# Pairwise feature interaction and five-layer MLP over 2048 samples

A Trainium2 kernel in raw Bass, and a series of changes to it. Each change is traced through the code, then its result is given.

The kernel computes 27×27 Gram matrices per sample, selects the distinct pairs, joins them to the dense features and runs five dense layers on four chunks of 512 samples. Weights and activations are split into high and low float32r parts, and each product of the two is three matmuls accumulated in PSUM. The first chunk's Grams run as 16 plain slices before the chunk loop; later chunks' Grams are cut into 32 halves that `plan` places between the matmul steps of the chunk in front. The sync engine issues the loads, the scalar engine evacuates PSUM and applies the ReLUs, the vector engine makes low parts and pair sums, and the tensor engine does the matmuls and transposes. Hand-counted semaphores order every buffer; `w0raw`, `w2raw`, `w3raw` and `xpad` share bytes with buffers that replace them.

## The inputs

The reference program's inputs, by name, type and shape:

~~~text
r_bottom_output: float32 [2048, 27, 128]
L0_rec_W0: float32 [1024, 480]
L0_rec_b0: float32 [1024]
L0_rec_W1: float32 [1024, 1024]
L0_rec_b1: float32 [1024]
L0_rec_W2: float32 [512, 1024]
L0_rec_b2: float32 [512]
L0_rec_W3: float32 [256, 512]
L0_rec_b3: float32 [256]
L0_rec_W4: float32 [1, 256]
L0_rec_b4: float32 [1]
~~~

## The kernel

This version passes the check below.

~~~python
import numpy as np
import concourse.bass as bass
from concourse import mybir
from contextlib import ExitStack
BATCH, INPUTS, EMB = 2048, 27, 128
SIZES = [1024, 1024, 512, 256]
P = 128
CHUNK = 512
CHUNKS = BATCH // CHUNK
SUB = 128
SUBS = CHUNK // SUB
GROUP = 4
QUAD = P // GROUP
SLICE_GROUPS = 8
HALF_GROUPS = SLICE_GROUPS // 2
SCOLS = SLICE_GROUPS * GROUP * INPUTS
EVEN = INPUTS + INPUTS % 2
GCOLS = GROUP * EVEN
USED = (GROUP - 1) * QUAD + INPUTS
BANK = 512
SLICES_SUB = SUB // (GROUP * SLICE_GROUPS)
SLICES = SUBS * SLICES_SUB
HALVES = 2 * SLICES
SQUARES = ((1, 12), (2, 6), (4, 3))
CORNERS = (8, 3)
ENDS = INPUTS - 25
DIAG = QUAD + 1
PAIR_SLOTS = sum(n * side * side for n, side in SQUARES + (CORNERS,)) + INPUTS * ENDS
PAIR_OPS = len(SQUARES) + 2
PAIR_TILES = 3
PAIRS_TILE = PAIR_SLOTS // PAIR_TILES
assert PAIR_SLOTS == PAIR_TILES * PAIRS_TILE and PAIRS_TILE < P
KT0 = 1 + PAIR_TILES
ZERO_ROW = PAIRS_TILE
XSLOTS = 4
KT1, KT2, KT3 = SIZES[0] // P, SIZES[1] // P, SIZES[2] // P
MT0, MT1, MT2, MT3 = (s // P for s in SIZES)
TILES = MT0 + MT1 + MT2 + MT3
LOAD = 1024
W0_LOADS = KT0
W2_LOADS = KT2 * SIZES[2] // LOAD
assert SIZES[0] == KT1 * P == KT3 * SIZES[3] == LOAD and MT1 % 2 == 0 and SLICES % XSLOTS == 0
def slot_pairs():
    slots = []
    for n, side in SQUARES:
        slots += [(2 * side * b + i, 2 * side * b + side + 1 + j)
                  for b in range(n) for i in range(side) for j in range(side)]
    n, side = CORNERS
    slots += [(side * b + i, side * b + 1 + j) for b in range(n) for i in range(side) for j in range(side)]
    slots += [(i, INPUTS - ENDS + j) for i in range(INPUTS) for j in range(ENDS)]
    return slots
def pair_features():
    rows = np.full((KT0, P), -1)
    rows[0] = np.arange(EMB)
    seen = set()
    for n, (i, j) in enumerate(slot_pairs()):
        lo, hi = min(i, j), max(i, j)
        if lo < hi and (lo, hi) not in seen:
            seen.add((lo, hi))
            rows[1 + n // PAIRS_TILE, n % PAIRS_TILE] = EMB + hi * (hi - 1) // 2 + lo
    assert len(seen) == INPUTS * (INPUTS - 1) // 2
    rows[KT0 - 1, ZERO_ROW] = EMB + INPUTS * (INPUTS - 1) // 2
    return rows
def rec_program(nc, x_t, x0_t, w0, w1, w2, w3, w4, biases, b4, out):
    f32, f32r = mybir.dt.float32, mybir.dt.float32r
    ALU = mybir.AluOpType
    ACT = mybir.ActivationFunctionType
    ctx = ExitStack()
    with ctx:
        def sb(name, shape, dt=f32):
            return ctx.enter_context(nc.sbuf_tensor(name, shape, dt))
        def sem(name):
            return ctx.enter_context(nc.semaphore(name))
        with nc.sbuf_tensor("w0raw", [P, KT0, SIZES[0]], f32) as w0raw, \
                nc.sbuf_tensor("w2raw", [P, KT2 * SIZES[2]], f32) as w2raw, \
                nc.sbuf_tensor("w3raw", [P, KT3 * SIZES[3]], f32) as w3raw:
            pass
        w0l, w2l = sb("w0l", [P, KT0, SIZES[0]], f32r), sb("w2l", [P, KT2 * SIZES[2]], f32r)
        w3l = sb("w3l", [P, KT3 * SIZES[3]], f32r)
        w0h, w2h = sb("w0h", [P, KT0, SIZES[0]], f32r), sb("w2h", [P, KT2 * SIZES[2]], f32r)
        w3h = sb("w3h", [P, KT3 * SIZES[3]], f32r)
        w1s = sb("w1s", [P, 2, 2, KT1 * P], f32r)
        w1_parts = nc.dram_tensor("w1_parts", [MT1, P, 2, KT1 * P], f32, kind="Internal").ap()
        w4raw = sb("w4raw", [P, MT3, 1])
        w4s = sb("w4s", [P, MT3, 2], f32r)
        stage = sb("stage", [P, 2, LOAD])
        bias = sb("bias", [P, MT0 + MT1 + MT2 + MT3])
        bias4 = sb("bias4", [P, 1])
        ident = sb("ident", [P, P])
        xraw = sb("xraw", [P, XSLOTS, SCOLS])
        with nc.sbuf_tensor("xpad", [P, 2 * XSLOTS, SLICE_GROUPS * GROUP, QUAD], f32) as xpad:
            pass
        xs = sb("xs", [P, XSLOTS, 2, SLICE_GROUPS * GROUP, QUAD], f32r)
        x0raw = sb("x0raw", [P, CHUNK])
        grams2 = sb("grams2", [P, 2, SLICE_GROUPS, 2, INPUTS])
        grams = sb("grams", [P, SUB // GROUP, INPUTS])
        turned = sb("turned", [P, INPUTS, QUAD])
        pairs = sb("pairs", [P, PAIR_TILES * PAIRS_TILE])
        featH, featL = sb("featH", [P, KT0, CHUNK], f32r), sb("featL", [P, KT0, CHUNK], f32r)
        h1h, h1l = sb("h1h", [P, MT0, CHUNK], f32r), sb("h1l", [P, MT0, CHUNK], f32r)
        h2h, h2l = sb("h2h", [P, 2, CHUNK], f32r), sb("h2l", [P, 2, CHUNK], f32r)
        act_out = sb("act_out", [P, 2, CHUNK])
        y = stage[0:1, :, :].rearrange("o a b -> o (a b)")
        H3 = MT0 - MT2
        work = ctx.enter_context(nc.psum_tensor("work", [P, 2, BANK], f32))
        acc = ctx.enter_context(nc.psum_tensor("acc", [P, 4, BANK], f32))
        gps = ctx.enter_context(nc.psum_tensor("gps", [P, 2, BANK], f32))
        small_in = sem("small_in")
        w0_in = [sem(f"w0_in{n}") for n in range(W0_LOADS)]
        w2_in, w3_in = [sem(f"w2_in{n}") for n in range(W2_LOADS)], sem("w3_in")
        w_in = [sem(f"w_in{i}") for i in range(2)]
        x_in = [sem(f"x_in{i}") for i in range(XSLOTS)]
        x0_in = sem("x0_in")
        ident_zero, ident_done, zero_done = sem("ident_zero"), sem("ident_done"), sem("zero_done")
        table_in = sem("table_in")
        xpads_zero, pads_done = sem("xpads_zero"), sem("pads_done")
        w0_hi, w0_done = sem("w0_hi"), sem("w0_done")
        w1_hi, w1_done = sem("w1_hi"), sem("w1_done")
        w2_hi, w2_done = sem("w2_hi"), sem("w2_done")
        w3_hi, w3_done = sem("w3_hi"), sem("w3_done")
        w1_kept = [sem(f"w1_kept{i}") for i in range(2)]
        w1_in = [sem(f"w1_in{i}") for i in range(2)]
        w4_hi, w4_done = sem("w4_hi"), sem("w4_done")
        xpad_done = sem("xpad_done")
        xh_done, xl_done = sem("xh_done"), sem("xl_done")
        gram_done, grams_out, half_sums = sem("gram_done"), sem("grams_out"), sem("half_sums")
        turned_done, pairs_done = sem("turned_done"), sem("pairs_done")
        pairs_t, pairs_hi, pairs_lo = sem("pairs_t"), sem("pairs_hi"), sem("pairs_lo")
        dense_hi, dense_done = sem("dense_hi"), sem("dense_done")
        left_done, left_relu = sem("left_done"), sem("left_relu")
        left_hi, left_split = sem("left_hi"), sem("left_split")
        tile_done, relu_done = sem("tile_done"), sem("relu_done")
        hi_done, split_done = sem("hi_done"), sem("split_done")
        logits_done, y_done, out_done = sem("logits_done"), sem("y_done"), sem("out_done")
        def ge(eng, s, value):
            if not (isinstance(value, int) and value <= 0):
                eng.wait_ge(s, value)
        def at_first(c):
            return isinstance(c, int) and c == 0
        def by_sample(buf, p):
            return buf[:, p % XSLOTS, :].rearrange("p (b n) -> p b n", n=INPUTS)
        def w0_piece(buf, n):
            width = SIZES[0] // W0_LOADS
            return buf[:, :, n * width:(n + 1) * width]
        def w2_part(buf, n):
            return buf[:, n * LOAD:(n + 1) * LOAD]
        def parts(g, p):
            return SLICES * (g - 1) + p + 1
        def kept(m):
            return 16 * (m // 2 + 1)
        def refilled(c, m):
            return 16 * (MT1 // 2 * (c - 1) + m // 2 + 1)
        EARLY = 2
        def nth(c, layer, m, more=True):
            if layer == 0 and m < EARLY:
                return m if at_first(c) else TILES * c + (m - EARLY if m == 0 else m)
            first = {0: 0, 1: MT0, 2: MT0 + MT1, 3: MT0 + MT1 + MT2 + (1 if more else 0)}
            return TILES * c + first[layer] + m
        def slot(layer, m, more=True):
            return nth(0, layer, m, more) % 2 if (layer, m) != (0, 1) else 1
        L0_STEPS = KT0 * (MT0 - EARLY)
        L1_STEPS = KT1 * MT1
        STEPS = L0_STEPS + L1_STEPS + MT2 * KT2
        TURN_BEHIND = 10
        def plan(starts, gap, last):
            half_at, turn_at, step = {}, {}, None
            for h in range(HALVES):
                step = starts[h] if h < len(starts) else step + 3
                sub, behind = divmod(h - 1 - TURN_BEHIND, 2 * SLICES_SUB)
                if behind == 0 and sub >= 0:
                    turn_at[step] = sub
                    step += gap
                half_at[step] = h
            turn_at[last] = SUBS - 1
            assert sorted(turn_at.values()) == list(range(SUBS)) and max(half_at) < last < STEPS
            return half_at, turn_at
        plans = [plan([2, 6, 10, 14, 19], 2, STEPS - 3)] + [plan([1], 3, STEPS - 6)] * (CHUNKS - 2) + [({}, {})]
        def before(c, step):
            half_at, turn_at = plans[c]
            return (sum(x < step for x in half_at), sum(x < step for x in turn_at))
        LEFT, RIGHT = slice(0, CHUNK // 2), slice(CHUNK // 2, CHUNK)
        SMALL_AFTER = 9
        W0_AFTER = [6, 8, 10, 12]
        W0_HI_AFTER = [6, 8, 10, 12]
        W4_AT = 12
        WARM = 15
        TRANSPOSE_AT = SLICES_SUB + 3
        LAST_TURN = 4
        def columns(c):
            return RIGHT if at_first(c) else slice(0, CHUNK)
        AHEAD = XSLOTS - 1
        def loads_at(m):
            return range(2 * m + 2 * XSLOTS + 2, min(2 * m + 2 * XSLOTS + 4, SLICES))
        def pair_bank(first):
            return acc[:, 2, :] if first else gps[:, 0, :]
        def first_banks(p):
            banks = gps[:, :, :], acc[:, 0:2, :], work[:, :, :]
            return banks[p % 3]
        def banks_used(p):
            return p - 3
        def first_grams(s):
            return grams2[:, :, :, :, :].rearrange("p a g t n -> p (a g t) n") if s % 2 else grams[:, :, :]
        block = ctx.enter_context(nc.Block())
        W1_AT = {38: 2, 50: 3, 62: 4, 74: 5, 86: 6, 98: 7}
        W2_AT = {34: 0, 54: 1, 78: 2, 102: 3}
        W3_AT = 106
        assert all(L0_STEPS + KT1 + (KT1 + MT2) * (m - 2) < at < L0_STEPS + KT1 + (KT1 + MT2) * (m - 1) - MT2
                   for at, m in W1_AT.items())
        def interleave(c, on_half, on_turn, on_tile, after_tile, on_step=lambda step: None):
            half_at, turn_at = plans[c]
            step = 0
            def passed(steps):
                nonlocal step
                for step in range(step, step + steps):
                    if step in half_at:
                        on_half(half_at[step])
                    if step in turn_at:
                        on_turn(turn_at[step])
                    on_step(step)
                step += 1
            for m in range(EARLY, MT0):
                passed(KT0)
                on_tile(0, m)
            for m in range(MT1):
                passed(KT1)
                on_tile(1, m)
                if m:
                    passed(MT2)
                after_tile(m)
            passed(MT2)
        @block.sync
        def _(sp):
            def load_x(g, p):
                n = SLICES * g + p
                if isinstance(g, int) and n < SLICES + XSLOTS:
                    ge(sp, xpad_done, n - XSLOTS + 1)
                elif p < XSLOTS:
                    sp.wait_ge(gram_done, 2 * (n - XSLOTS + 1))
                else:
                    sp.wait_ge(xl_done, parts(g, p - XSLOTS))
                sp.dma_start(xraw[:, p % XSLOTS, :], x_t[n, :, :]).then_inc(x_in[p % XSLOTS], 16)
            def load_x0(g):
                ge(sp, dense_done, g)
                sp.dma_start(x0raw[:, :], x0_t[g, :, :]).then_inc(x0_in, 16)
            def load_w1(m):
                if m >= 2:
                    sp.wait_ge(w1_done, m - 1)
                sp.dma_start(stage[:, m % 2, :], w1[m, :, :]).then_inc(w_in[m % 2], 16)
            def keep_w1(m):
                sp.wait_ge(w1_done, m + 1)
                sp.dma_start(w1_parts[m, :, :, :], w1s[:, m % 2, :, :].bitcast(f32)).then_inc(w1_kept[m % 2], 16)
            def refill_w1(c, m):
                sp.wait_ge(w1_kept[m % 2], kept(m))
                sp.wait_ge(tile_done, nth(c, 1, m - 2) + 1 if m >= 2 else nth(c - 1, 1, MT1 - 2 + m) + 1)
                sp.dma_start(w1s[:, m % 2, :, :].bitcast(f32), w1_parts[m, :, :, :]).then_inc(w1_in[m % 2], 16)
            for p in range(SLICES):
                load_x(0, p)
                if p == SMALL_AFTER:
                    sp.dma_start(bias[:, :], biases).then_inc(small_in, 16)
                    sp.dma_start(w4raw[:, :, :], w4).then_inc(small_in, 16)
                    sp.dma_start(bias4[:, :], b4.to_broadcast([P, 1])).then_inc(small_in, 16)
                if p in W0_AFTER:
                    n = W0_AFTER.index(p)
                    sp.dma_start(w0_piece(w0raw, n), w0_piece(w0.rearrange("k p m -> p k m"), n)).then_inc(w0_in[n], 16)
                if p == W0_AFTER[0] + 1:
                    load_x0(0)
            for p in range(2):
                load_x(1, p)
            for m in range(2):
                load_w1(m)
            for p in range(2, XSLOTS):
                load_x(1, p)
            for n in range(W2_LOADS):
                sp.dma_start(w2_part(w2raw, n), w2[n, :, :]).then_inc(w2_in[n], 16)
            sp.dma_start(w3raw[:, :], w3).then_inc(w3_in, 16)
            load_x0(1)
            def body(c):
                more, later = c + 1 < CHUNKS, c + 2 < CHUNKS
                for m in range(2 if c else 0):
                    refill_w1(c, m)
                if c == 0:
                    x_before_keep = {0: (4, 5), 1: (6, 7, 8), 2: (9, 10), 3: (11, 12), 4: (13, 14), 5: (15,)}
                elif more:
                    for p in range(XSLOTS, 2 * XSLOTS + 2):
                        load_x(c + 1, p)
                for m in range(MT1):
                    if c == 0:
                        for p in x_before_keep.get(m, ()):
                            load_x(c + 1, p)
                        keep_w1(m)
                        if m + 2 < MT1:
                            load_w1(m + 2)
                    else:
                        if m + 2 < MT1:
                            refill_w1(c, m + 2)
                        for p in loads_at(m) if more else []:
                            load_x(c + 1, p)
                    if later and m == 3:
                        load_x0(c + 2)
                if later:
                    for p in range(XSLOTS):
                        load_x(c + 2, p)
            for c in range(CHUNKS):
                body(c)
            sp.wait_ge(y_done, CHUNKS)
            sp.dma_start(out.rearrange("(o p) t -> o (p t)", o=1), y[:, :]).then_inc(out_done, 16)
            sp.wait_ge(out_done, 16)
        @block.gpsimd
        def _(pool):
            pool.memset(ident[:, :], 0.0).then_inc(ident_zero, 1)
            pool.wait_ge(ident_zero, 1)
            pool.affine_select(out=ident[:, :], in_=ident[:, :], compare_op=ALU.not_equal, fill=1.0, base=0,
                               pattern=[[-1, P]], channel_multiplier=1).then_inc(ident_done, 1)
        @block.scalar
        def _(act):
            def grams_from_psum(g, h):
                n = HALVES * g + h
                act.wait_ge(gram_done, n + 1)
                if h % 2 == 0 and h >= 4:
                    act.wait_ge(half_sums, SLICES * (g - 1) + h // 2 - 1)
                at = h % 2 * HALF_GROUPS
                for q in range(GROUP):
                    rows = slice(q * QUAD, min((q + 1) * QUAD, USED))
                    src = gps[rows].rearrange("p b (g w) -> p (b g) w", w=2 * P)[:, :, 0:2 * GCOLS]
                    src = src.rearrange("p g (t c) -> p g t c", c=GCOLS)
                    last = act.activation(grams2[rows, h // 2 % 2, at:at + HALF_GROUPS, :, :],
                                          src[:, :, :, q * EVEN:q * EVEN + INPUTS], ACT.Copy)
                last.then_inc(grams_out, 1)
            def first_from_psum(p):
                act.wait_ge(gram_done, 2 * (p + 1))
                s = p // SLICES_SUB
                if p % SLICES_SUB == 0:
                    ge(act, turned_done, s - 1)
                at = p % SLICES_SUB * SLICE_GROUPS
                for q in range(GROUP):
                    rows = slice(q * QUAD, (q + 1) * QUAD)
                    src = first_banks(p)[rows, :, 0:HALF_GROUPS * GROUP * INPUTS]
                    src = src.rearrange("p b (g c) -> p b g c", c=GROUP * INPUTS)
                    dst = first_grams(s)[rows, at:at + SLICE_GROUPS, :].rearrange("p (b g) n -> p b g n", b=2)
                    last = act.activation(dst, src[:, :, :, q * INPUTS:(q + 1) * INPUTS], ACT.Copy)
                last.then_inc(grams_out, 2)
            def pairs_hi_part(g, s, first=False):
                act.wait_ge(pairs_t, SUBS * g + s + 1)
                dst = featH[0:PAIRS_TILE, 1:KT0, s * SUB:(s + 1) * SUB]
                src = pair_bank(first)[0:PAIRS_TILE, 0:PAIR_TILES * SUB].rearrange("p (t b) -> p t b", b=SUB)
                act.activation(dst, src, ACT.Copy).then_inc(pairs_hi, 1)
            def relu(c, layer, m, bank, more=True):
                n, row = nth(c, layer, m, more), [0, MT0, MT0 + MT1, MT0 + MT1 + MT2][layer] + m
                act.wait_ge(tile_done, n + 1)
                ge(act, split_done, n - 1)
                cols = columns(c) if layer == 0 else slice(0, CHUNK)
                act.activation(act_out[:, slot(layer, m, more), cols], bank[:, cols], ACT.Relu,
                               bias=bias[:, row:row + 1]).then_inc(relu_done, 1)
            def relu_left(m):
                act.wait_ge(left_done, m + 1)
                ge(act, left_split, m - 1)
                act.activation(act_out[:, m % 2, LEFT], work[:, m % 2, LEFT], ACT.Relu, bias=bias[:, m:m + 1])\
                   .then_inc(left_relu, 1)
            def w0_hi_part(n):
                act.wait_ge(w0_in[n], 16)
                act.activation(w0_piece(w0h, n), w0_piece(w0raw, n), ACT.Copy).then_inc(w0_hi, 1)
            def w2_hi_part(n):
                act.wait_ge(w2_in[n], 16)
                act.activation(w2_part(w2h, n), w2_part(w2raw, n), ACT.Copy).then_inc(w2_hi, 1)
            def w3_hi_part():
                act.wait_ge(w3_in, 16)
                act.activation(w3h[:, :], w3raw[:, :], ACT.Copy).then_inc(w3_hi, 1)
            def w1_hi_part(m):
                act.wait_ge(w_in[m % 2], kept(m))
                if m >= 2:
                    act.wait_ge(tile_done, nth(0, 1, m - 2) + 1)
                    act.wait_ge(w1_kept[m % 2], kept(m - 2))
                act.activation(w1s[:, m % 2, 0, :], stage[:, m % 2, :], ACT.Copy).then_inc(w1_hi, 1)
            act.wait_ge(ident_done, 1)
            act.activation(act_out[:, 0, 0:1], ident[:, 0:1], ACT.Copy).then_inc(table_in, 1)
            act.wait_ge(table_in, 1)
            act.wait_ge(zero_done, 2)
            for p in range(SLICES):
                first_from_psum(p)
                if p >= TRANSPOSE_AT and (p - TRANSPOSE_AT) % SLICES_SUB == 0:
                    pairs_hi_part(0, (p - TRANSPOSE_AT) // SLICES_SUB, True)
                if p in W0_HI_AFTER:
                    w0_hi_part(W0_HI_AFTER.index(p))
                if p == W4_AT:
                    act.wait_ge(small_in, 48)
                    act.activation(w4s[:, :, 0:1], w4raw[:, :, :], ACT.Copy).then_inc(w4_hi, 1)
            for m in range(MT0):
                if m == LAST_TURN:
                    pairs_hi_part(0, SUBS - 1, True)
                relu_left(m)
                if m in (3, 5):
                    w1_hi_part(m // 2 - 1)
            def body(c, more):
                def on_half(h):
                    if more:
                        grams_from_psum(c + 1, h)
                def on_turn(s):
                    if more:
                        pairs_hi_part(c + 1, s)
                def on_tile(layer, m):
                    relu(c, layer, m, work[:, m % 2, :])
                def after_tile(m):
                    pass
                def on_step(step):
                    if c == 0 and step in W1_AT:
                        w1_hi_part(W1_AT[step])
                    if c == 0 and step in W2_AT:
                        w2_hi_part(W2_AT[step])
                    if c == 0 and step == W3_AT:
                        w3_hi_part()
                interleave(c, on_half, on_turn, on_tile, after_tile, on_step)
                for m in range(MT2):
                    relu(c, 2, m, acc[:, m, :])
                if more:
                    relu(c + 1, 0, 0, work[:, 0, :])
                for m in range(MT3):
                    relu(c, 3, m, acc[:, m, :], more)
                if more:
                    relu(c + 1, 0, 1, work[:, 1, :])
            for m in range(EARLY):
                relu(0, 0, m, work[:, m, :])
            for c in range(CHUNKS):
                body(c, c + 1 < CHUNKS)
        @block.vector
        def _(dve):
            for i in range(XSLOTS):
                dve.memset(xpad[:, 2 * i:2 * i + 2, :, INPUTS:], 0.0).then_inc(xpads_zero, 1)
            def input_parts(g, p):
                n = SLICES * g + p
                hi, lo = xs[:, p % XSLOTS, 0, :, 0:INPUTS], xs[:, p % XSLOTS, 1, :, 0:INPUTS]
                dve.wait_ge(x_in[p % XSLOTS], 16 * (SLICES // XSLOTS * g + p // XSLOTS + 1))
                ge(dve, gram_done, 2 * (n - XSLOTS + 1))
                dve.tensor_copy(hi, by_sample(xraw, p)).then_inc(xh_done, 1)
                dve.wait_ge(xh_done, parts(g, p))
                dve.tensor_tensor(lo, by_sample(xraw, p), hi.bitcast(f32), ALU.subtract).then_inc(xl_done, 1)
            def dense_parts(g):
                dve.wait_ge(x0_in, 16 * (g + 1))
                dve.tensor_copy(featH[:, 0, :], x0raw[:, :]).then_inc(dense_hi, 1)
                dve.wait_ge(dense_hi, g + 1)
                dve.tensor_tensor(featL[:, 0, :], x0raw[:, :], featH[:, 0, :].bitcast(f32), ALU.subtract)\
                   .then_inc(dense_done, 1)
            def half_sum(g, p):
                n = SLICES * g + p
                dve.wait_ge(grams_out, 2 * (n + 1))
                ge(dve, turned_done, SUBS * g + p // SLICES_SUB)
                at = p % SLICES_SUB * SLICE_GROUPS
                dve.scalar_tensor_tensor(out=grams[0:USED, at:at + SLICE_GROUPS, :],
                                         in0=grams2[0:USED, p % 2, :, 0, :], scalar=0.5,
                                         in1=grams2[0:USED, p % 2, :, 1, :], op0=ALU.mult, op1=ALU.add)\
                   .then_inc(half_sums, 1)
            def rectangles():
                v = turned[:, 0, 0:1]
                def both(at, col, blocks, apart, rows, cols):
                    size = blocks * rows * cols
                    dst = pairs[:, at:at + size].rearrange("p (b i j) -> p b i j", i=rows, j=cols)
                    direct = bass.AP(v.tensor, v.offset + col,
                                     [v.ap[0], (apart * DIAG, blocks), (QUAD, rows), (1, cols)])
                    across = bass.AP(v.tensor, v.offset + col * QUAD,
                                     [v.ap[0], (apart * DIAG, blocks), (1, rows), (QUAD, cols)])
                    return dst, direct, across
                at = 0
                for n, side in SQUARES:
                    yield both(at, side + 1, n, 2 * side, side, side)
                    at += n * side * side
                n, side = CORNERS
                yield both(at, 1, n, side, side, side)
                at += n * side * side
                yield both(at, INPUTS - ENDS, 1, 0, INPUTS, ENDS)
            def first_pairs(s):
                dve.wait_ge(grams_out, 2 * SLICES_SUB * (s + 1))
                ge(dve, pairs_done, PAIR_OPS * s)
                dve.transpose(turned[:, :, :], first_grams(s).rearrange("p g m -> p m g")).then_inc(turned_done, 1)
                dve.wait_ge(turned_done, s + 1)
                ge(dve, pairs_t, s)
                for dst, one, _ in rectangles():
                    dve.tensor_copy(dst, one).then_inc(pairs_done, 1)
            def pair_products(g, s):
                n = SUBS * g + s
                dve.wait_ge(half_sums, SLICES_SUB * (n + 1 - SUBS))
                dve.wait_ge(pairs_done, PAIR_OPS * n)
                dve.transpose(turned[:, :, :], grams[:, :, :].rearrange("p g m -> p m g")).then_inc(turned_done, 1)
                dve.wait_ge(turned_done, n + 1)
                dve.wait_ge(pairs_t, n)
                for dst, one, other in rectangles():
                    dve.tensor_tensor(dst, one, other, ALU.add).then_inc(pairs_done, 1)
            def half_point(g, h):
                p = h // 2
                if h % 2 == 0:
                    ahead = AHEAD if g > 1 else AHEAD - 1
                    if p + ahead < SLICES:
                        input_parts(g, p + ahead)
                else:
                    half_sum(g, p)
                    if p % SLICES_SUB == SLICES_SUB - 1:
                        pair_products(g, p // SLICES_SUB)
            def pairs_lo_part(g, s, first=False):
                dve.wait_ge(pairs_hi, SUBS * g + s + 1)
                at = slice(s * SUB, (s + 1) * SUB)
                src = pair_bank(first)[0:PAIRS_TILE, 0:PAIR_TILES * SUB].rearrange("p (t b) -> p t b", b=SUB)
                dve.tensor_tensor(featL[0:PAIRS_TILE, 1:KT0, at], src, featH[0:PAIRS_TILE, 1:KT0, at].bitcast(f32),
                                  ALU.subtract).then_inc(pairs_lo, 1)
            def split(c, layer, m, hi, lo, more=True):
                n, cols = nth(c, layer, m, more), columns(c) if layer == 0 else slice(0, CHUNK)
                full, hi, lo = act_out[:, slot(layer, m, more), cols], hi[:, cols], lo[:, cols]
                dve.wait_ge(relu_done, n + 1)
                dve.tensor_copy(hi, full).then_inc(hi_done, 1)
                dve.wait_ge(hi_done, n + 1)
                dve.tensor_tensor(lo, full, hi.bitcast(f32), ALU.subtract).then_inc(split_done, 1)
            def answers(c):
                dve.wait_ge(logits_done, c + 1)
                dst = y[:, :].rearrange("o (p t) -> o t p", t=CHUNKS * SUBS)[:, c * SUBS:(c + 1) * SUBS, :]
                dve.tensor_scalar(dst, acc[0:1, 3, :].rearrange("o (s p) -> o s p", p=SUB), bias4[0:1, 0:1], None,
                                  ALU.add).then_inc(y_done, 1)
            def split_left(m):
                full, hi, lo = act_out[:, m % 2, LEFT], h1h[:, m, LEFT], h1l[:, m, LEFT]
                dve.wait_ge(left_relu, m + 1)
                dve.tensor_copy(hi, full).then_inc(left_hi, 1)
                dve.wait_ge(left_hi, m + 1)
                dve.tensor_tensor(lo, full, hi.bitcast(f32), ALU.subtract).then_inc(left_split, 1)
            def w0_lo_part(n):
                dve.wait_ge(w0_hi, n + 1)
                dve.tensor_tensor(w0_piece(w0l, n), w0_piece(w0raw, n), w0_piece(w0h, n).bitcast(f32),
                                  ALU.subtract).then_inc(w0_done, 1)
            def w1_lo_part(m):
                dve.wait_ge(w1_hi, m + 1)
                dve.tensor_tensor(w1s[:, m % 2, 1, :], stage[:, m % 2, :], w1s[:, m % 2, 0, :].bitcast(f32),
                                  ALU.subtract).then_inc(w1_done, 1)
            def w2_lo_part(n):
                dve.wait_ge(w2_hi, n + 1)
                dve.tensor_tensor(w2_part(w2l, n), w2_part(w2raw, n), w2_part(w2h, n).bitcast(f32), ALU.subtract)\
                   .then_inc(w2_done, 1)
            def w3_lo_part():
                dve.wait_ge(w3_hi, 1)
                dve.tensor_tensor(w3l[:, :], w3raw[:, :], w3h[:, :].bitcast(f32), ALU.subtract).then_inc(w3_done, 1)
            def zero_pads(i):
                dve.wait_ge(gram_done, 2 * (SLICES - 2 * (XSLOTS - 1 - i)))
                dve.memset(xs[:, i, :, :, INPUTS:].bitcast(f32), 0.0).then_inc(pads_done, 1)
            def pad_input(p):
                dve.wait_ge(x_in[p % XSLOTS], 16 * (p // XSLOTS + 1))
                ge(dve, gram_done, 2 * (p - 2 * XSLOTS + 1))
                dve.tensor_copy(xpad[:, p % (2 * XSLOTS), :, 0:INPUTS], by_sample(xraw, p)).then_inc(xpad_done, 1)
            dve.memset(featH[:, KT0 - 1, :].bitcast(f32), 0.0).then_inc(zero_done, 1)
            dve.memset(featL[:, KT0 - 1, :].bitcast(f32), 0.0).then_inc(zero_done, 1)
            dve.wait_ge(zero_done, 2)
            dve.wait_ge(xpads_zero, XSLOTS)
            for p in range(8):
                pad_input(p)
            first_pairs(0)
            for p in range(8, 10):
                pad_input(p)
            pad_input(10)
            pairs_lo_part(0, 0, True)
            w0_lo_part(0)
            pad_input(11)
            first_pairs(1)
            pad_input(12)
            w0_lo_part(1)
            dense_parts(0)
            pad_input(13)
            pairs_lo_part(0, 1, True)
            pad_input(14)
            w0_lo_part(2)
            pad_input(15)
            first_pairs(2)
            w0_lo_part(3)
            dve.wait_ge(w4_hi, 1)
            dve.tensor_tensor(w4s[:, :, 1:2], w4raw[:, :, :], w4s[:, :, 0:1].bitcast(f32), ALU.subtract)\
               .then_inc(w4_done, 1)
            zero_pads(0)
            input_parts(1, 0)
            pairs_lo_part(0, 2, True)
            first_pairs(3)
            split_left(0)
            split_left(1)
            zero_pads(1)
            input_parts(1, 1)
            split_left(2)
            split_left(3)
            pairs_lo_part(0, 3, True)
            split_left(4)
            split_left(5)
            w1_lo_part(0)
            split_left(6)
            split_left(7)
            for i in range(2, XSLOTS):
                zero_pads(i)
            def body(c, more):
                def on_half(h):
                    if more:
                        half_point(c + 1, h)
                def on_turn(s):
                    if more:
                        pairs_lo_part(c + 1, s)
                def on_tile(layer, m):
                    if layer == 0:
                        split(c, 0, m, h1h[:, m, :], h1l[:, m, :])
                        if c and m == EARLY + 1:
                            answers(c - 1)
                        if c == 0 and m == MT0 - 1:
                            w1_lo_part(1)
                    else:
                        split(c, 1, m, h2h[:, m % 2, :], h2l[:, m % 2, :])
                def after_tile(m):
                    if more and m == 2:
                        dense_parts(c + 1)
                def on_step(step):
                    if c == 0 and step in W1_AT:
                        w1_lo_part(W1_AT[step])
                    if c == 0 and step in W2_AT:
                        w2_lo_part(W2_AT[step])
                    if c == 0 and step == W3_AT:
                        w3_lo_part()
                interleave(c, on_half, on_turn, on_tile, after_tile, on_step)
                for m in range(MT2):
                    split(c, 2, m, h1h[:, H3 + m, :], h1l[:, H3 + m, :])
                if more:
                    split(c + 1, 0, 0, h1h[:, 0, :], h1l[:, 0, :])
                later = c + 2 < CHUNKS
                if later:
                    input_parts(c + 2, 0)
                for m in range(MT3):
                    split(c, 3, m, h2h[:, m, :], h2l[:, m, :], more)
                if later:
                    input_parts(c + 2, 1)
                if more:
                    split(c + 1, 0, 1, h1h[:, 1, :], h1l[:, 1, :])
                if later:
                    input_parts(c + 2, 2)
                if not more:
                    answers(c)
            for m in range(EARLY):
                split(0, 0, m, h1h[:, m, :], h1l[:, m, :])
            for c in range(CHUNKS):
                body(c, c + 1 < CHUNKS)
        @block.tensor
        def _(pe):
            def product(dst, wh, wl, ah, al, start, stop):
                pe.matmul(dst, wl, ah, start=start, stop=False)
                pe.matmul(dst, wh, ah, start=False, stop=False)
                return pe.matmul(dst, wh, al, start=False, stop=stop)
            def first_gram(p):
                pe.wait_ge(xpad_done, p + 1)
                ge(pe, grams_out, 2 * (banks_used(p) + 1))
                for k in range(SLICE_GROUPS):
                    four = xpad[:, p % (2 * XSLOTS), k * GROUP:(k + 1) * GROUP, :]
                    at = k % HALF_GROUPS * GROUP * INPUTS
                    last = pe.matmul(first_banks(p)[:, k // HALF_GROUPS, at:at + GROUP * INPUTS],
                                     four.rearrange("p b n -> p (b n)"), four[:, :, 0:INPUTS], start=True, stop=True)
                last.then_inc(gram_done, 2)
            def gram_half(g, h, turned_before):
                n, p = HALVES * g + h, h // 2
                pe.wait_ge(xl_done, parts(g, p))
                pe.wait_ge(grams_out, n)
                pe.wait_ge(pairs_lo, SUBS * g + turned_before)
                for j in range(HALF_GROUPS):
                    k = h % 2 * HALF_GROUPS + j
                    four = slice(k * GROUP, (k + 1) * GROUP)
                    last = pe.matmul(gps[0:USED, j // 2, j % 2 * 2 * P:j % 2 * 2 * P + 2 * GCOLS],
                                     xs[:, p % XSLOTS, 0, four, :].rearrange("p b n -> p (b n)")[:, 0:USED],
                                     xs[:, p % XSLOTS, :, four, 0:EVEN], start=True, stop=True)
                last.then_inc(gram_done, 1)
            def transpose_pairs(g, s, halves_before, first=False):
                pe.wait_ge(pairs_done, PAIR_OPS * (SUBS * g + s + 1))
                if first:
                    ge(pe, pairs_lo, s)
                else:
                    pe.wait_ge(grams_out, HALVES * g + halves_before)
                for t in range(PAIR_TILES):
                    last = pe.transpose(pair_bank(first)[0:PAIRS_TILE, t * SUB:(t + 1) * SUB],
                                        pairs[:, t * PAIRS_TILE:(t + 1) * PAIRS_TILE], ident[:, :])
                last.then_inc(pairs_t, 1)
            def layer0_products(m, samples, after_step=lambda: None):
                cols = slice(m * P, (m + 1) * P)
                for k in range(KT0):
                    rows = slice(0, P if k == 0 else PAIRS_TILE if k < KT0 - 1 else ZERO_ROW + 1)
                    last = product(work[:, m % 2, samples], w0h[rows, k, cols], w0l[rows, k, cols],
                                   featH[rows, k, samples], featL[rows, k, samples], k == 0, k == KT0 - 1)
                    if k < KT0 - 1:
                        after_step()
                return last
            def layer0_left(m):
                if m == 0:
                    pe.wait_ge(grams_out, 2 * (SLICES - 1))
                    pe.wait_ge(dense_done, 1)
                    pe.wait_ge(pairs_lo, SUBS // 2)
                if m % (MT0 // W0_LOADS) == 0:
                    pe.wait_ge(w0_done, m // (MT0 // W0_LOADS) + 1)
                ge(pe, left_relu, m - 1)
                layer0_products(m, LEFT).then_inc(left_done, 1)
            def layer0(c, m, after_step=lambda: None):
                if m == 0:
                    pe.wait_ge(dense_done, c + 1)
                    pe.wait_ge(pairs_lo, SUBS * (c + 1))
                if at_first(c) and m < EARLY:
                    pe.wait_ge(left_relu, MT0 - 1 + m)
                if m >= EARLY:
                    pe.wait_ge(relu_done, nth(c, 0, m) - 1)
                layer0_products(m, columns(c), after_step).then_inc(tile_done, 1)
            def layer1(c, m, k):
                if k == 0:
                    if at_first(c):
                        pe.wait_ge(w1_done, m + 1)
                    else:
                        pe.wait_ge(w1_in[m % 2], refilled(c, m))
                    pe.wait_ge(relu_done, nth(c, 1, m) - 1)
                if m == 0 and at_first(c):
                    pe.wait_ge(left_split, k + 1)
                if m == 0:
                    pe.wait_ge(split_done, nth(c, 0, max(k, EARLY)) + (k >= EARLY))
                cols = slice(k * P, (k + 1) * P)
                last = product(work[:, m % 2, :], w1s[:, m % 2, 0, cols], w1s[:, m % 2, 1, cols],
                               h1h[:, k, :], h1l[:, k, :], k == 0, k == KT1 - 1)
                if k == KT1 - 1:
                    last.then_inc(tile_done, 1)
            def layer2(c, k, after_step):
                pe.wait_ge(split_done, nth(c, 1, k) + 1)
                if c == 0 and k % 2 == 0:
                    pe.wait_ge(w2_done, k // 2 + 1)
                for m in range(MT2):
                    cols = slice(k * SIZES[2] + m * P, k * SIZES[2] + (m + 1) * P)
                    last = product(acc[:, m, :], w2h[:, cols], w2l[:, cols], h2h[:, k % 2, :], h2l[:, k % 2, :],
                                   k == 0, k == KT2 - 1)
                    if k == KT2 - 1:
                        last.then_inc(tile_done, 1)
                    after_step()
            def layer3(c, m):
                for k in range(KT3):
                    if m == 0:
                        pe.wait_ge(split_done, nth(c, 2, k) + 1)
                    cols = slice(k * SIZES[3] + m * P, k * SIZES[3] + (m + 1) * P)
                    last = product(acc[:, m, :], w3h[:, cols], w3l[:, cols], h1h[:, H3 + k, :], h1l[:, H3 + k, :],
                                   k == 0, k == KT3 - 1)
                last.then_inc(tile_done, 1)
            def layer4(c, more):
                pe.wait_ge(w4_done, 1)
                for k in range(MT3):
                    n, whole = nth(c, 3, k, more), acc[0:1, 3, :]
                    pe.wait_ge(hi_done, n + 1)
                    pe.matmul(whole, w4s[:, k, 1:2], h2h[:, k, :], start=k == 0, stop=False)
                    pe.matmul(whole, w4s[:, k, 0:1], h2h[:, k, :], start=False, stop=False)
                    pe.wait_ge(split_done, n + 1)
                    last = pe.matmul(whole, w4s[:, k, 0:1], h2l[:, k, :], start=False, stop=k == MT3 - 1)
                last.then_inc(logits_done, 1)
            pe.wait_ge(ident_done, 1)
            for _ in range(WARM):
                pe.transpose(acc[:, 3, 0:P], ident[:, :], ident[:, :])
            for p in range(SLICES):
                first_gram(p)
                if p >= TRANSPOSE_AT and (p - TRANSPOSE_AT) % SLICES_SUB == 0:
                    transpose_pairs(0, (p - TRANSPOSE_AT) // SLICES_SUB, 0, True)
            for m in range(MT0):
                if m == LAST_TURN:
                    transpose_pairs(0, SUBS - 1, 0, True)
                layer0_left(m)
            for m in range(EARLY):
                layer0(0, m)
            def body(c, more):
                half_at, turn_at = plans[c]
                step = 0
                def after_step():
                    nonlocal step
                    if more and step in half_at:
                        gram_half(c + 1, half_at[step], before(c, step)[1])
                    if more and step in turn_at:
                        transpose_pairs(c + 1, turn_at[step], before(c, step)[0])
                    step += 1
                if c == 0:
                    pe.wait_ge(pads_done, XSLOTS)
                for m in range(EARLY, MT0):
                    layer0(c, m, after_step)
                    after_step()
                    if c and m == EARLY:
                        layer4(c - 1, True)
                for m in range(MT1):
                    for k in range(KT1):
                        layer1(c, m, k)
                        after_step()
                    if m:
                        layer2(c, m - 1, after_step)
                layer2(c, KT2 - 1, after_step)
                if more:
                    layer0(c + 1, 0)
                if c == 0:
                    pe.wait_ge(w3_done, 1)
                for m in range(MT3):
                    layer3(c, m)
                if more:
                    layer0(c + 1, 1)
                else:
                    layer4(c, False)
            for c in range(CHUNKS):
                body(c, c + 1 < CHUNKS)
def kernel(**inputs):
    import concourse.bacc as _bacc
    from concourse.bass_utils import run_bass_kernel_spmd as _run
    x = np.ascontiguousarray(inputs["r_bottom_output"])
    W = [np.ascontiguousarray(inputs[f"L0_rec_W{i}"]) for i in range(5)]
    b = [np.ascontiguousarray(inputs[f"L0_rec_b{i}"]) for i in range(5)]
    xs = x.reshape(GROUP, QUAD, CHUNKS * SUBS, INPUTS, EMB)
    x_t = xs.transpose(2, 1, 0, 3, 4).reshape(CHUNKS * SLICES, SLICE_GROUPS * GROUP * INPUTS, EMB).transpose(0, 2, 1)
    x0_t = x[:, 0, :].reshape(P, CHUNKS, SUBS, EMB).transpose(1, 3, 2, 0).reshape(CHUNKS, EMB, CHUNK)
    rows = pair_features()
    w0 = np.zeros((KT0, P, SIZES[0]), W[0].dtype)
    w0[rows >= 0] = W[0].T[rows[rows >= 0]]
    w1 = W[1].reshape(MT1, P, KT1, P).transpose(0, 3, 2, 1).reshape(MT1, P, KT1 * P)
    w2 = W[2].T.reshape(KT2, P, SIZES[2]).transpose(1, 0, 2).reshape(P, W2_LOADS, LOAD).transpose(1, 0, 2)
    w3 = W[3].T.reshape(KT3, P, SIZES[3]).transpose(1, 0, 2).reshape(P, KT3 * SIZES[3])
    w4 = W[4].reshape(MT3, P, 1).transpose(1, 0, 2)
    biases = np.concatenate([v.reshape(-1, P) for v in b[:4]]).T
    nc = _bacc.Bacc("TRN2", target_bir_lowering=False, num_devices=1, dynamic_dma_scratch_size=1024)
    arrays = {}
    def given(name, a):
        arrays[name] = np.ascontiguousarray(a)
        return nc.dram_tensor(name, arrays[name].shape, mybir.dt.from_np(a.dtype), kind="ExternalInput").ap()
    args = [given("x_t", x_t), given("x0_t", x0_t), given("w0_t", w0), given("w1_t", w1), given("w2_t", w2),
            given("w3_t", w3), given("w4_t", w4), given("biases", biases), given("b4", b[4].reshape(1, 1))]
    out = nc.dram_tensor("out_0", (BATCH, 1), mybir.dt.float32, kind="ExternalOutput").ap()
    rec_program(nc, *args, out.rearrange("(p t) a -> p (t a)", p=P))
    r = _run(nc, [arrays], core_ids=[0])
    return r.results[0]["out_0"]
~~~

## The check

Each version is built for the chip and then run in the instruction-level simulator with its race detector on. The run must end, and the outputs must be finite and agree with the reference within bounds. A version can fail by a data race (a PSUM bank conflict among them), a semaphore race, a deadlock, NaN or inf, wrong values, a read of memory that it has not written, or a refusal by the build. The simulator fills memory that was never written with NaN and refuses most reads of bytes that still belong to an earlier tile.

## Change 1, to the kernel above

~~~diff
--- before.py
+++ after.py
@@ -174,17 +174,17 @@
             turn_at[last] = SUBS - 1
             assert sorted(turn_at.values()) == list(range(SUBS)) and max(half_at) < last < STEPS
             return half_at, turn_at
-        plans = [plan([2, 6, 10, 14, 19], 2, STEPS - 3)] + [plan([1], 3, STEPS - 6)] * (CHUNKS - 2) + [({}, {})]
+        plans = [plan([3, 8, 13, 18, 23], 2, STEPS - 2)] + [plan([1], 3, STEPS - 6)] * (CHUNKS - 2) + [({}, {})]
         def before(c, step):
             half_at, turn_at = plans[c]
             return (sum(x < step for x in half_at), sum(x < step for x in turn_at))
         LEFT, RIGHT = slice(0, CHUNK // 2), slice(CHUNK // 2, CHUNK)
         SMALL_AFTER = 9
-        W0_AFTER = [6, 8, 10, 12]
-        W0_HI_AFTER = [6, 8, 10, 12]
+        W0_AFTER = [5, 7, 8, 10]
+        W0_HI_AFTER = [4, 7, 9, 11]
         W4_AT = 12
         WARM = 15
-        TRANSPOSE_AT = SLICES_SUB + 3
+        TRANSPOSE_AT = SLICES_SUB + 2
         LAST_TURN = 4
         def columns(c):
             return RIGHT if at_first(c) else slice(0, CHUNK)
@@ -548,14 +548,14 @@
             first_pairs(0)
             for p in range(8, 10):
                 pad_input(p)
+            w0_lo_part(0)
             pad_input(10)
             pairs_lo_part(0, 0, True)
-            w0_lo_part(0)
             pad_input(11)
             first_pairs(1)
             pad_input(12)
+            dense_parts(0)
             w0_lo_part(1)
-            dense_parts(0)
             pad_input(13)
             pairs_lo_part(0, 1, True)
             pad_input(14)
~~~

The change respaces the first chunk's plan, moves the W0 loads and hi parts, runs the first transposes one slice earlier, and reorders vector work. Two things are to be checked: whether each `w0_in` load that `w0_hi_part` awaits can be issued before the scalar engine moves on, and whether `pairs_done` for `transpose_pairs` after `first_gram(6)` needs nothing the tensor engine issues later.

`load_x(0, p)` waits `xpad_done` for p - 3, and the W0 loads now follow slices 5, 7, 8 and 10, so the last of them needs `xpad_done` 7. `pad_input(0)` to `pad_input(7)` come right after the memsets on the vector engine and wait only on `x_in`, because `2 * (p - 2 * XSLOTS + 1)` is not positive up to p = 7. `load_x0(0)` waits for nothing. All four loads are therefore issued even while the scalar engine stands still, and `w0_hi_part` after slices 4, 7, 9 and 11 ends each wait.

After `first_gram(6)`, `transpose_pairs(0, 0, 0, True)` waits for `pairs_done` 5. Those five copies belong to `first_pairs(0)`, which follows `pad_input(7)` and waits for `grams_out` 8. `first_from_psum(0)` to `first_from_psum(3)` add 2 each and need `gram_done` 8, raised by `first_gram(3)`, already issued. The next two turns follow slices 10 and 14 and need `grams_out` 16 and 24, met by slices 7 and 11. The transposes write `acc[:, 2, :]`, a bank outside `first_banks`. Nothing awaited is issued later by the tensor engine. `w0_lo_part(0)`, now ahead of `pad_input(10)`, needs only `w0_hi` 1, raised after slice 4. The respaced plan puts the halves at steps 3 to 110 and the turns at 44, 70, 96 and 118 in one table that the scalar, vector and tensor engines read; `pair_products(1, 1)` at step 58 needs `pairs_t` 5 from step 44, and the last turn comes after half 31.

Verdict: it passes the check.

Result: the version passed the check.

## Change 2, to the kernel above

~~~diff
--- before.py
+++ after.py
@@ -174,7 +174,7 @@
             turn_at[last] = SUBS - 1
             assert sorted(turn_at.values()) == list(range(SUBS)) and max(half_at) < last < STEPS
             return half_at, turn_at
-        plans = [plan([2, 6, 10, 14, 19], 2, STEPS - 3)] + [plan([1], 3, STEPS - 6)] * (CHUNKS - 2) + [({}, {})]
+        plans = [plan([3, 8, 13, 18, 23], 2, STEPS - 2)] + [plan([1], 3, STEPS - 6)] * (CHUNKS - 2) + [({}, {})]
         def before(c, step):
             half_at, turn_at = plans[c]
             return (sum(x < step for x in half_at), sum(x < step for x in turn_at))
@@ -548,14 +548,14 @@
             first_pairs(0)
             for p in range(8, 10):
                 pad_input(p)
+            w0_lo_part(0)
             pad_input(10)
             pairs_lo_part(0, 0, True)
-            w0_lo_part(0)
             pad_input(11)
             first_pairs(1)
             pad_input(12)
+            dense_parts(0)
             w0_lo_part(1)
-            dense_parts(0)
             pad_input(13)
             pairs_lo_part(0, 1, True)
             pad_input(14)
~~~

The change respaces the first chunk's plan, with its last turn at `STEPS - 2`, and moves `w0_lo_part(0)` and `dense_parts(0)` earlier on the vector engine. Two things are to be checked: whether `w0_hi` reaches 1 without `pad_input(10)` or `pairs_lo_part(0, 0, True)`, and whether all engines meet the respaced halves and turns in an order that leaves no circular wait.

`w0_hi_part(0)` follows `first_from_psum(6)` on the scalar engine, which needs `gram_done` 14. `first_gram(6)` needs `xpad_done` 7 and `grams_out` 8, and `w0_in[0]` is loaded behind `load_x(0, 6)`, which needs `xpad_done` 3. Pads 0 to 9 all precede the moved `w0_lo_part(0)`, and the scalar engine's first `pairs_hi_part` comes only after slice 7. So `w0_hi` reaches 1 without slice 10 or any low pair part. `dense_parts(0)` needs only `x0_in` 16 and its own `dense_hi`.

The plan puts halves 0 to 4 at steps 3, 8, 13, 18 and 23, half 10 at 41, half 31 at 110, and turns at 44, 70, 96 and 118. The scalar, vector and tensor engines read the same table. `gram_half(1, h)` waits for `grams_out` 32 + h, raised by the half in front; slice q's `xl_done` comes at half 2q - 4 or in the preamble. `pair_products(1, 1)` at step 58 needs `pairs_t` 5, raised at 44. `load_w1(3)` queues behind `load_x(1, 8)`, which needs `xl_done` 5 from step 23, well ahead of its use at 50. Every wait points backward.

Verdict: it passes the check.

Result: the version passed the check.

## Change 3, to the kernel above

~~~diff
--- before.py
+++ after.py
@@ -582,7 +582,8 @@
             w1_lo_part(0)
             split_left(6)
             split_left(7)
-            for i in range(2, XSLOTS):
+            half_point(1, 0)
+            for i in range(1, XSLOTS):
                 zero_pads(i)
             def body(c, more):
                 def on_half(h):
@@ -601,7 +602,7 @@
                     else:
                         split(c, 1, m, h2h[:, m % 2, :], h2l[:, m % 2, :])
                 def after_tile(m):
-                    if more and m == 2:
+                    if more and c and m == 2:
                         dense_parts(c + 1)
                 def on_step(step):
                     if c == 0 and step in W1_AT:
~~~

The change calls `half_point(1, 0)` before the chunk loop, starts the following `zero_pads` loop at 1, and limits the `dense_parts` call in `after_tile` to nonzero `c`. Two things are to be checked: whether `input_parts(1, 2)` runs exactly once, so that `xl_done` counts protect `xraw`, and whether `dense_done` reaches 2 for `layer0(1, 0)` and `load_x0(2)`.

`half_point(1, 0)` takes the even branch with `ahead` 2 and calls `input_parts(1, 2)`. Chunk 0's plan still holds half 0 at step 2, so `on_half(0)` calls it again. After `input_parts(1, 0)` and `input_parts(1, 1)`, the added call lifts `xl_done` to 3, which is what `load_x(1, 6)` waits for. The chunk-loop items queued ahead of that load need `xl_done` 1 and 2 and `w1_done` 1, all given before the chunk loop.

That load overwrites `xraw` slot 6 % 4 = 2 and carries `x_in[2]` from 80 to 96. The `tensor_copy` of the second `input_parts(1, 2)` waits only for `x_in[2]` 80 and `gram_done` 30, both already reached, and reads slot 2. No wait orders the read against the load, so slice 6 can land under a read meant for slice 2: a data race.

`dense_done` fails too. With `c` zero, `dense_parts(1)` never runs, the count stays 1, and `load_x0(2)` and `layer0(1, 0)` wait for 2. Those stand at `m == 3` and at the end of chunk 0, so the race at step 2 is met first.

Verdict: it fails with a data race.

Result: the version failed with a data race.

~~~text
RaceCondition: Single-core race (core 0)
READ(xraw) without proper synchronization with prior op WRITE(xraw) that updates x_in2 to 96, but this READ only waited on x_in2 >= 80. The prior op is SDMA packets on HWDGE queue of SP (qSPDynamicHW) engines 0,1,2,3,4,5,6,7,8,9,10,11,12,13,14,15 (#40 on engine 0).
Prior Instruction I-114 :  SP DMACopy wait:S[xl_done]>=3 out=[dt.float32@xraw_set+1728:[[3456, 128], [1, 864]]] in=[dt.float32@x_t_set+2433024:[[864, 128], [1, 864]]] queue=qSPDynamicHW mode=Copy oob_is_err=True cce_op=AluOpType.bypass single_packet=False ant_dge_precooked=True  update:S[x_in2]+=16
Current Instruction I-1460 : DVE TensorCopy wait:S[gram_done]>=30 out=[dt.float32r@xs_set+4096:[[8192, 128], [32, 32], [1, 27]]] in=[dt.float32@xraw_set+1728:[[3456, 128], [1, 864]]]  update:S[xh_done]++1
~~~

## Change 4, on top of change 1

~~~diff
--- before.py
+++ after.py
@@ -161,12 +161,11 @@
         L0_STEPS = KT0 * (MT0 - EARLY)
         L1_STEPS = KT1 * MT1
         STEPS = L0_STEPS + L1_STEPS + MT2 * KT2
-        TURN_BEHIND = 10
-        def plan(starts, gap, last):
+        def plan(first, starts, turn_behind, gap, last):
             half_at, turn_at, step = {}, {}, None
-            for h in range(HALVES):
-                step = starts[h] if h < len(starts) else step + 3
-                sub, behind = divmod(h - 1 - TURN_BEHIND, 2 * SLICES_SUB)
+            for h in range(first, HALVES):
+                step = starts[h - first] if h - first < len(starts) else step + 3
+                sub, behind = divmod(h - 1 - turn_behind, 2 * SLICES_SUB)
                 if behind == 0 and sub >= 0:
                     turn_at[step] = sub
                     step += gap
@@ -174,14 +173,14 @@
             turn_at[last] = SUBS - 1
             assert sorted(turn_at.values()) == list(range(SUBS)) and max(half_at) < last < STEPS
             return half_at, turn_at
-        plans = [plan([3, 8, 13, 18, 23], 2, STEPS - 2)] + [plan([1], 3, STEPS - 6)] * (CHUNKS - 2) + [({}, {})]
+        plans = [plan(1, [2, 7, 12, 17, 22], 11, 2, STEPS - 4)] + [plan(0, [1], 10, 3, STEPS - 6)] * (CHUNKS - 2) + [({}, {})]
         def before(c, step):
             half_at, turn_at = plans[c]
-            return (sum(x < step for x in half_at), sum(x < step for x in turn_at))
+            return HALVES - len(half_at) + sum(x < step for x in half_at), sum(x < step for x in turn_at)
         LEFT, RIGHT = slice(0, CHUNK // 2), slice(CHUNK // 2, CHUNK)
         SMALL_AFTER = 9
-        W0_AFTER = [5, 7, 8, 10]
-        W0_HI_AFTER = [4, 7, 9, 11]
+        W0_AFTER = [9, 11, 12, 14]
+        W0_HI_AFTER = [8, 10, 12, 14]
         W4_AT = 12
         WARM = 15
         TRANSPOSE_AT = SLICES_SUB + 2
@@ -201,9 +200,9 @@
         def first_grams(s):
             return grams2[:, :, :, :, :].rearrange("p a g t n -> p (a g t) n") if s % 2 else grams[:, :, :]
         block = ctx.enter_context(nc.Block())
-        W1_AT = {38: 2, 50: 3, 62: 4, 74: 5, 86: 6, 98: 7}
-        W2_AT = {34: 0, 54: 1, 78: 2, 102: 3}
-        W3_AT = 106
+        W1_AT = {36: 2, 47: 3, 62: 4, 72: 5, 86: 6, 98: 7}
+        W2_AT = {33: 0, 58: 1, 77: 2, 103: 3}
+        DENSE_AT, W3_AT = 112, 114
         assert all(L0_STEPS + KT1 + (KT1 + MT2) * (m - 2) < at < L0_STEPS + KT1 + (KT1 + MT2) * (m - 1) - MT2
                    for at, m in W1_AT.items())
         def interleave(c, on_half, on_turn, on_tile, after_tile, on_step=lambda step: None):
@@ -548,14 +547,14 @@
             first_pairs(0)
             for p in range(8, 10):
                 pad_input(p)
-            w0_lo_part(0)
             pad_input(10)
             pairs_lo_part(0, 0, True)
+            w0_lo_part(0)
             pad_input(11)
             first_pairs(1)
             pad_input(12)
+            w0_lo_part(1)
             dense_parts(0)
-            w0_lo_part(1)
             pad_input(13)
             pairs_lo_part(0, 1, True)
             pad_input(14)
~~~

The change gives `plan` a first half and a turn distance, starts the first chunk's plan at half 1, and moves the W0, W1 and W2 work. Two things are to be checked: whether half 0 of chunk 1 is still issued on every engine, so that `gram_done` and `grams_out` reach their awaited counts, and whether the moved `w0_hi_part` and `w0_lo_part` waits form no cycle.

`plan(1, [2, 7, 12, 17, 22], 11, 2, STEPS - 4)` fills `half_at` from h = 1, so chunk 0's table holds 31 halves. `gram_half`, `grams_from_psum` and `half_point` are called for chunk 1 only through that table, and the diff adds no call for half 0. The first Gram phase leaves `gram_done` and `grams_out` at 32 each.

At step 2 the tensor engine reaches `gram_half(1, 1)` and waits for `grams_out` 32 + 1 = 33 before its matmuls. The scalar engine at the same step is in `grams_from_psum(1, 1)`, waiting for `gram_done` 32 + 1 + 1 = 34. Each waits for increments that the other makes only after its own wait. The vector engine's `half_sum(1, 0)` waits for `grams_out` 34, and `load_x(1, 6)` waits for `xl_done` 3, because half 0 also carried `input_parts(1, 2)`. The engines stop here for good.

The W0 waits close without a cycle: the loads after slices 9, 11, 12 and 14 need `xpad_done` 6, 8, 9 and 11. `w0_lo_part(0)` to `w0_lo_part(3)` follow pads 10, 12, 14 and 15, while their `w0_hi` counts follow slices 8, 10, 12 and 14, already padded.

Verdict: it deadlocks.

Result: the version deadlocked.

~~~text
DeadlockException: Deadlock detected!
simulate(): machine quiescent with 9 timeline(s) still parked — deadlock:
  Core 0: ACT waits for PE, PE waits for ACT.
  Core 0: ACT is stuck at I-444 (Activation, kernel.py:325): gram_done (Sem140) is 32 and must be >= 34. PE I-2695 (Matmult, kernel.py:657) would add 1, but comes 4 instructions after I-2691, where PE is stuck; 94 more instructions would add to it.
  Core 0: PE is stuck at I-2691 (EventSemaphore, just before kernel.py:657): grams_out (Sem141) is 32 and must be >= 33. ACT I-447 (Activation, kernel.py:325) would add 1, but comes 3 instructions after I-444, where ACT is stuck; 94 more instructions would add to it.
[cut]
~~~
